# A change to a kernel

A Trainium2 kernel in raw Bass. Each change is traced through the code before it is run; then its result is given, and at the end why.

## The inputs

From the reference program:

~~~python
kernel_name = 'mk_vit_tower_cls_d1_tok_img1024_r4_aed929'
~~~

The reference program's inputs, by name, type and shape:

~~~text
x: float32 [32, 3, 96, 96]
cls_tok: float32 [1, 1, 256]
L0_tok_w: float32 [256, 768]
L0_tok_b: float32 [256]
L0_tok_cls_token: float32 [256]
L0_tok_pos: float32 [37, 256]
L0_attn_mask: int32 [2, 512]
L0_attn_Wq: float32 [256, 256]
L0_attn_Wk: float32 [256, 256]
L0_attn_Wv: float32 [256, 256]
L0_attn_gq: float32 [16]
L0_attn_bq: float32 [16]
L0_attn_gk: float32 [16]
L0_attn_bk: float32 [16]
L0_attn_Wo: float32 [256, 256]
L0_attn_bo: float32 [256]
L0_ffn_ln_gamma: float32 [256]
L0_ffn_ln_beta: float32 [256]
L0_ffn_abel_w: float32 [256, 256]
L0_ffn_abel_b: float32 [256]
L0_ffn_moe_gate_w: float32 [256, 8]
L0_ffn_moe_gate_b: float32 [8]
L0_ffn_ew1: float32 [8, 256, 512]
L0_ffn_eb1: float32 [8, 512]
L0_ffn_ew2: float32 [8, 512, 256]
L0_ffn_eb2: float32 [8, 256]
L0_ffn_gens: float32 [3, 256, 256]
L0_ffn_gc_w: float32 [512, 1]
L0_ffn_gc_b: float32 [1]
~~~

## The kernel

This version passes the check below. Parts that the changes do not touch are left out, as marked.

~~~python
from contextlib import ExitStack
import concourse.bass as bass
import numpy as np
from concourse import mybir
B, SEQ, D = 32, 38, 256
IPT = 3
T = IPT * SEQ
NT = -(-B // IPT)
TLAST = B * SEQ - (NT - 1) * T
FK = 6
NH, HD = 16, 16
VW = HD + 1
E, HID = 8, 512
NS = (2 * B * SEQ + E * 127) // 128
PW = D + E
EPS = 1e-5
NEG = -1e30
G = 3
# ... lines 19 to 32 stand in the diff
    ctx = ExitStack()
    with ctx:
        def sb(name, width, dt=fp32):
            return ctx.enter_context(nc.sbuf_tensor(name, [128, width], dt))
        def sem(name):
            return ctx.enter_context(nc.semaphore(name))
        xs_dram = nc.dram_tensor("xs_rows", (NS * 128, D), fp32, kind="Internal").ap()
        ys_dram = nc.dram_tensor("ys_rows", (NS * 128, D), fp32, kind="Internal").ap()
        patch_sb = sb("patch_sb", 4 * FK * T)
        wtok_sb = sb("wtok_sb", FK * D)
        wqkv_sb = sb("wqkv_sb", 2 * 3 * D)
# ... lines 44 to 49 stand in the diff
        con_sb = sb("con_sb", NCONST)
        idb_sb = sb("idb_sb", T, bf16)
        maskb_sb = sb("maskb_sb", T, bf16)
        h_sb = sb("h_sb", NT * D)
        hb_sb = sb("hb_sb", NT * D)
        h1_sb = sb("h1_sb", NT * D)
        qk_sb = sb("qk_sb", NT * 2 * D)
        v_sb = sb("v_sb", NT * NH * VW)
        stage_sb = sb("stage_sb", 2 * D)
# ... lines 59 to 65 stand in the diff
        attT_sb = sb("attT_sb", 2 * T)
        mv_sb = sb("mv_sb", 2 * NT)
        mv2_sb = sb("mv2_sb", 2 * NT)
        ss_sb = sb("ss_sb", NT * 2 * NH)
        half_sb = sb("half_sb", 1)
        r1_sb = sb("r1_sb", NT)
        rr_sb = sb("rr_sb", 6 * NT)
        mx_sb = sb("mx_sb", NH)
        rc_sb = sb("rc_sb", NH)
# ... lines 75 to 83 left out
            return t_[0:T, ds(k * w, w)]
        b2_sb = p_sb[:, 0:E * D]
        y_sb = p_sb[:, E * D:E * D + G * 512]
        yT_sb = wtok_sb
        b1_sb = qk_sb[:, 0:E * HID]
# ... lines 89 to 99 stand in the diff
        YT = [yT_sb[:, n * 512:(n + 1) * 512] for n in range(G)]
        hid_sb, hidT_sb = sq_sb, stage_sb
        zero_sb = h1_sb[:, 0:NS * D // 4]
        rt_sb = sq_sb[:, 0:8 * E * NT]
        cmp_sb = pT_sb[:, 0:NS * E]
        wc_sb = pT_sb[:, 256:256 + 4 * NH]
# ... lines 106 to 109 left out
        xs_sb, xsT_sb = qn_sb[:, 0:2 * D], qn_sb[:, 2 * D:4 * D]
        ys_sb = pT_sb
        bank = [ctx.enter_context(nc.psum_tensor(f"bank{n}", [128, 512], fp32)) for n in range(8)]
        d_tok = [sem(f"d_tok{k}") for k in range(FK)]
        d_con, d_qkv, d_w, d_exp = sem("d_con"), sem("d_qkv"), sem("d_w"), sem("d_exp")
        d_patch = [sem(f"d_patch{n}") for n in range(4)]
        d_zero, d_b, d_gen, d_scat = sem("d_zero"), sem("d_b"), sem("d_gen"), sem("d_scat")
        d_xs = [sem("d_xs0"), sem("d_xs1")]
        d_ys_c1 = [sem("d_ys0_c1"), sem("d_ys1_c1")]
        d_gather = [sem(f"d_gather{n}") for n in range(NT)]
        d_out = sem("d_out")
        consts_set, zero_set, half_set = sem("consts_set"), sem("zero_set"), sem("half_set")
        dve_chain, pool_chain = sem("dve_chain"), sem("pool_chain")
        embedded, h_added_cr = sem("embedded"), sem("h_added_cr")
        stats1, rstd1, hb_set = sem("stats1"), sem("rstd1"), sem("hb_set")
        w_centred, xh_set, xh_turned, xT_set_cr = sem("w_centred"), sem("xh_set"), sem("xh_turned"), sem("xT_set_cr")
        qk_made, v_made, qk_squared_cr, v_kept_cr, ss_set_cr = (
# ... lines 127 to 132 stand in the diff
        h1_stats, rstd2 = sem("h1_stats"), sem("rstd2")
        zs_set, z_turned, zT_set_cr, pre_made, pre_kept_cr = (
            sem("zs_set"), sem("z_turned"), sem("zT_set_cr"), sem("pre_made"), sem("pre_kept_cr"))
        top_set, idx_set, abel_set = sem("top_set"), sem("idx_set"), sem("abel_set")
        onehot_set, ranked, slots_set, experts_set = sem("onehot_set"), sem("ranked"), sem("slots_set"), sem("experts_set")
        gap_set, ratio_set, resid_set, abelw_set = sem("gap_set"), sem("ratio_set"), sem("resid_set"), sem("abelw_set")
        n_part, n_max, n_scaled, v_staged = sem("n_part"), sem("n_max"), sem("n_scaled"), sem("v_staged")
        x_made, x_kept, x_turned, x_evac, p_made, y_set = (
            sem("x_made"), sem("x_kept"), sem("x_turned"), sem("x_evac"), sem("p_made"), sem("y_set"))
        var_set, root_set = sem("var_set"), sem("root_set")
        z_bounded = sem("z_bounded")
        poly_set, stats_done = sem("poly_set"), sem("stats_done")
        s_made, s_kept_cr, s_turned, s_evac = sem("s_made"), sem("s_kept_cr"), sem("s_turned"), sem("s_evac")
        e_made, e_kept, e_turned, e_evac = sem("e_made"), sem("e_kept"), sem("e_turned"), sem("e_evac")
        xs_turned, xsT_set, hid_made, hid_biased_cr, gelu_set = (
            sem("xs_turned"), sem("xsT_set"), sem("hid_made"), sem("hid_biased_cr"), sem("gelu_set"))
        hid_turned_c1, hidT_set_c1, ys_made, ys_set_cr = sem("hid_turned_c1"), sem("hidT_set_c1"), sem("ys_made"), sem("ys_set_cr")
        m1_set, moe_set, moe_turned, moeT_set, rot_made, rot_kept, z_set = (
            sem("m1_set"), sem("moe_set"), sem("moe_turned"), sem("moeT_set"), sem("rot_made"), sem("rot_kept"), sem("z_set"))
        gexp_set, gate_set, diff_set, out_set = sem("gexp_set"), sem("gate_set"), sem("diff_set"), sem("out_set")
        ident = con_sb[:, K_ID:K_ID + 128]
        identT = con_sb[0:T, K_ID:K_ID + T]
        def col(c):
            return col_sb[:, c:c + 1]
        def pairs(eng, step, n):
# ... lines 158 to 183 stand in the diff
        def _(sp):
            sp.sem_inc(d_ys_c1[0], 16)
            sp.sem_inc(d_ys_c1[1], 16)
            sp.dma_start(patch_sb[:, 0:FK * T], patches[0]).then_inc(d_patch[0], 16)
            for k in range(FK):
                sp.dma_start(wtok_sb[:, k * D:(k + 1) * D], w_tok[:, k * D:(k + 1) * D]).then_inc(d_tok[k], 16)
            for t in range(1, 4):
                sp.dma_start(patch_sb[:, t * FK * T:(t + 1) * FK * T], patches[t]).then_inc(d_patch[t], 16)
            sp.dma_start(con_sb[:, :], consts).then_inc(d_con, 16)
            sp.dma_start(wqkv_sb[:, :], w_qkv).then_inc(d_qkv, 16)
            for t in range(4, NT):
                sp.wait_ge(embedded, t - 3)
                s = t % 4
                sp.dma_start(patch_sb[:, s * FK * T:(s + 1) * FK * T], patches[t]).then_inc(d_patch[s], 16)
            sp.dma_start(wo_sb[:, :], w_o).then_inc(d_w, 16)
            sp.dma_start(wpre_sb[:, :], w_pre).then_inc(d_w, 16)
            sp.wait_ge(zero_set, 1)
            zview = xs_dram.rearrange("(p a) d -> p (a d)", p=128)
            ZW = NS * D // 4
# ... lines 203 to 214 stand in the diff
            def store(j, s):
                sp.wait_ge(ys_set_cr, j + 3)
                sp.dma_start(ys_dram[ds(j * 128, 128), :], ys_sb[:, s * D:(s + 1) * D]).then_inc(d_ys_c1[s], 16)
            def slot_step(j, s):
                sp.wait_ge(xs_turned, j + 3)
                load(j + 4, s)
                store(j, s)
            sp.wait_ge(d_scat, 16 * 2 * NT)
            load(0, 0)
            load(1, 1)
            sp.wait_ge(y_set, G)
            sp.dma_start(b1_sb, b1.broadcast_to([128, E * HID])).then_inc(d_b, 16)
            for j in range(2):
                sp.wait_ge(xs_turned, j + 1)
                load(j + 2, j)
            pairs(sp, slot_step, NS - 4)
            for j in range(NS - 4, NS):
                store(j, j % 2)
            def out_tile(t):
                sp.wait_ge(out_set, t + 1)
                sp.dma_start(out[ds(t * T, T), :], h1_sb[0:T, ds(t * D, D)]).then_inc(d_out, 16)
            with sp.Fori(0, NT - 1) as t:
                out_tile(t)
            sp.wait_ge(out_set, NT)
            sp.dma_start(out[(NT - 1) * T:B * SEQ, :], h1_sb[0:TLAST, (NT - 1) * D:NT * D]).then_inc(d_out, 16)
            sp.wait_ge(d_out, 16 * NT)
        @block.gpsimd
        def _(pool):
# ... lines 243 to 251 left out
            def rstd_of(a, b, count):
# ... lines 253 to 255 left out
                pool.tensor_tensor(r1_sb[0:T, a:b], r1_sb[0:T, a:b], half_sb[0:T, :].broadcast_to([T, b - a]),
                                   ALU.pow).then_inc(rstd1, 1)
            rstd_of(0, 8, 8)
            rstd_of(8, NT, NT)
# ... lines 260 to 277 stand in the diff
                m2 = mv2_sb[0:T, 2 * a:2 * b].rearrange("p (t c) -> p t c", c=2)[:, :, 0]
                half = half_sb[0:T, :].broadcast_to([T, b - a])
                R = [rr_sb[0:T, n * NT + a:n * NT + b] for n in range(5)]
                link(pool.tensor_scalar(R[0], v2, EPS, None, ALU.add))
                link(pool.tensor_scalar(R[1], R[0], EPS, None, ALU.mult))
# ... lines 283 to 285 left out
                link(pool.tensor_tensor(R[2], m2, R[1], ALU.mult))
                link(pool.tensor_scalar(R[2], R[2], -1.0, None, ALU.mult))
                link(pool.tensor_tensor(R[3], m2, R[0], ALU.mult))
                link(pool.tensor_scalar(R[3], R[3], -1.0, None, ALU.mult))
# ... lines 290 to 314 left out
        def _(act):
            act.dma_start(row_sb[:, :], rows).then_inc(d_con, 16)
            act.dma_start(col_sb[:, :], cols).then_inc(d_con, 16)
            act.sem_inc(xT_set_cr, 2)
            act.sem_inc(qk_squared_cr, 2)
            act.sem_inc(evac_cr, 2)
            act.sem_inc(zT_set_cr, 2)
            act.sem_inc(hidT_set_c1, 1)
            def keep_xT(t, s):
                act.wait_ge(xh_turned, t + 1)
                nc.scalar.activation(xT_sb[:, s * 2 * T:(s + 1) * 2 * T], bank[s][:, 0:2 * T], ACT.Copy).then_inc(xT_set_cr, 1)
            def qkv_step(t, s, more=True):
# ... lines 327 to 329 left out
                nc.scalar.activation(qk_sb[0:T, ds(t * 2 * D, 2 * D)], bank[4 + s][0:T, :], ACT.Copy)
                act.wait_ge(ss_set_cr, t + 1)
                nc.scalar.activation(sq_sb[0:T, s * 2 * D:(s + 1) * 2 * D], bank[4 + s][0:T, :], ACT.Square).then_inc(qk_squared_cr, 1)
            act.wait_ge(d_con, 48)
            keep_xT(0, 0)
            def root(n):
                a, b = (0, 8 * 2 * NH) if n == 0 else (8 * 2 * NH, NT * 2 * NH)
                act.wait_ge(var_set, n + 1)
                nc.scalar.activation(newton_sb[0:T, a:b], ss_sb[0:T, a:b], ACT.Sqrt).then_inc(root_set, 1)
            pairs(act, qkv_step, 8)
            root(0)
            qkv_step(NT - 3, 0)
# ... lines 342 to 356 stand in the diff
                nc.scalar.activation(p, p, ACT.Exp).then_inc(probs_set, 1)
            def keep_pT(u, b, g):
                act.wait_ge(turned, u + 1)
                nc.scalar.activation(pT_sb[0:T, (g % 2) * 4 * T:(g % 2 + 1) * 4 * T], bank[b][0:T, 0:4 * T], ACT.Copy).then_inc(evac_cr, 1)
            def keep_attT(u, b):
# ... lines 362 to 370 stand in the diff
                    keep_attT(*u["A"])
                keep_pT(*u["P2"], 2)
                keep_pT(*u["P3"], 3)
# ... lines 374 to 381 stand in the diff
            keep_attT(*LAST_USE)
            act.wait_ge(rstd2, 1)
            def stage_z(t, s):
                nc.scalar.activation(stage_sb[0:T, s * D:(s + 1) * D], h1_sb[0:T, ds(t * D, D)], ACT.Identity,
                                     scale=rr_sb[0:T, ds(NT + t, 1)], bias=rr_sb[0:T, ds(2 * NT + t, 1)]).then_inc(zs_set, 1)
            def keep_zT(t, s):
                act.wait_ge(z_turned, t + 1)
                for c in range(2):
                    last = nc.scalar.activation(xT_sb[:, (2 * s + c) * T:(2 * s + c + 1) * T], bank[s][:, c * T:(c + 1) * T],
                                                ACT.Identity, scale=col(C_GAM + c), bias=col(C_BET + c))
# ... lines 392 to 402 left out
            pairs(act, pre_step, NT - 3)
# ... lines 404 to 408 left out
            nc.scalar.activation(h1_sb[0:T, :].rearrange("p (t d) -> p t d", d=D),
                                 v_sb[0:T, 0:NT * PW].rearrange("p (t d) -> p t d", d=PW)[:, :, 0:D], ACT.Gelu).then_inc(abel_set, 1)
            x = 0
            for dst, b0 in ((A2, 5), (A3, 2), (A4, 5)):
                for n in range(G):
                    x += 1
                    act.wait_ge(x_made, x)
                    nc.scalar.activation(dst[n], bank[b0 + n][:, :], ACT.Copy).then_inc(x_kept, 1)
            act.wait_ge(slots_set, 2)
            for n in range(G):
                act.wait_ge(x_turned, n + 1)
                nc.scalar.activation(A4T[n], bank[n % 2][:, :], ACT.Copy).then_inc(x_evac, 1)
            squarings = act.value_load(nrmi_sb[0:1, 2:3], min_val=SQUARINGS, max_val=20)
            with act.Fori(0, squarings) as j:
                for n in range(G):
                    act.wait_ge(s_turned, 3 * j + n + 1)
                    nc.scalar.activation(YT[n], bank[n][:, :], ACT.Copy).then_inc(s_evac, 1)
# ... lines 426 to 435 left out
            def slot_step(j, s, ahead=2):
                act.wait_ge(hid_turned_c1, j + 2)
                nc.scalar.activation(hidT_sb[:, :], bank[0][:, :], ACT.Copy).then_inc(hidT_set_c1, 1)
# ... lines 439 to 448 left out
            for n in range(2):
                act.wait_ge(e_turned, n + 1)
                nc.scalar.activation(YT[n], bank[4 + 2 * n][:, :], ACT.Copy).then_inc(e_evac, 1)
            def weigh(t):
# ... lines 453 to 456 left out
                nc.scalar.activation(sq_sb[0:n, s * D:(s + 1) * D], qk_sb[0:n, t * D:(t + 1) * D], ACT.Copy,
                                     scale=wt_sb[0:n, 2 * NT + t:2 * NT + t + 1]).then_inc(m1_set, 1)
            def keep_moeT(t):
                s = t % 2
                act.wait_ge(moe_turned, t + 1)
                nc.scalar.activation(xT_sb[:, s * 2 * T:(s + 1) * 2 * T], bank[s][:, 0:2 * T], ACT.Copy).then_inc(moeT_set, 1)
            def gate_exp(t):
                n = real(t)
                act.wait_ge(z_bounded, t + 1)
                nc.scalar.activation(z_sb[0:n, 2 * NT + t:2 * NT + t + 1], z_sb[0:n, NT + t:NT + t + 1], ACT.Exp,
                                     scale=-1.0).then_inc(gexp_set, 1)
# ... lines 468 to 475 left out
        def _(dve):
# ... lines 477 to 485 left out
            dve.sem_inc(h1_added_c1, 1)
            dve.wait_ge(d_con, 48)
            nc.vector.memset(z_sb[:, :], 0.0)
            nc.vector.tensor_copy(idb_sb[0:T, :], identT).then_inc(consts_set, 1)
            nc.vector.tensor_copy(maskb_sb[0:T, :], con_sb[0:T, K_MASK:K_MASK + T]).then_inc(consts_set, 1)
            link(nc.vector.tensor_tensor(row_sb[0:T, R_BASE:R_BASE + D], row_sb[0:T, R_BASE:R_BASE + D], row_sb[0:T, R_POS:R_POS + D], ALU.add))
            def stats(src, t):
                nc.vector.bn_stats(stat_sb[0:T, ds(6 * t, 6)], src[0:T, ds(t * D, D)]).then_inc(stats_done, 1)
# ... lines 494 to 505 left out
            def aggregate(dst, a, b, before, done):
                for t in range(a, b):
                    dve.wait_ge(stats_done, before + t + 1)
                    nc.vector.bn_aggr(dst[0:T, 2 * t:2 * t + 2], stat_sb[0:T, 6 * t:6 * t + 6]).then_inc(done, 1)
            aggregate(mv_sb, 0, 8, 0, stats1)
            dve.wait_ge(d_qkv, 16)
            for k in range(2):
# ... lines 513 to 516 left out
                nc.vector.tensor_tensor(w3, w3, m.unsqueeze(2).broadcast_to([128, 2 * NH, HD]), ALU.add).then_inc(w_centred, 1)
# ... lines 518 to 524 left out
            def norm_x(t, s):
                nc.vector.tensor_scalar(stage_sb[0:T, s * D:(s + 1) * D], h_sb[0:T, ds(t * D, D)],
                                        mv_sb[0:T, ds(2 * t, 1)], r1_sb[0:T, ds(t, 1)], ALU.subtract, ALU.mult).then_inc(xh_set, 1)
            def qkv_step(t, s, more=True):
# ... lines 529 to 533 left out
                nc.vector.tensor_copy(v[:, :, 0:HD], bank[2 + s][0:T, 0:D].rearrange("p (h d) -> p h d", d=HD)).then_inc(v_kept_cr, 1)
# ... lines 535 to 538 left out
            def variance(n):
                a, b = (0, 8 * 2 * NH) if n == 0 else (8 * 2 * NH, NT * 2 * NH)
                dve.wait_ge(ss_set_cr, (8 if n == 0 else NT) + 2)
                nc.vector.tensor_scalar(ss_sb[0:T, a:b], ss_sb[0:T, a:b], 1.0 / HD, EPS, ALU.mult, ALU.add).then_inc(var_set, 1)
            def newton(n):
                a, b = (0, 8 * 2 * NH) if n == 0 else (8 * 2 * NH, NT * 2 * NH)
                v, r = ss_sb[0:T, a:b], newton_sb[0:T, a:b]
                u = newton_sb[0:T, NT * 2 * NH + a:NT * 2 * NH + b]
                dve.wait_ge(root_set, n + 1)
                link(nc.vector.reciprocal(r, r))
                link(nc.vector.tensor_tensor(u, r, r, ALU.mult))
                link(nc.vector.tensor_tensor(u, u, v, ALU.mult))
                link(nc.vector.tensor_scalar(u, u, -0.5, 1.5, ALU.mult, ALU.add))
                link(nc.vector.tensor_tensor(v, r, u, ALU.mult))
# ... lines 553 to 555 left out
            pairs(dve, qkv_step, 8)
            variance(0)
            qkv_step(NT - 3, 0)
            newton(0)
            qkv_step(NT - 2, 1, False)
            qkv_step(NT - 1, 0, False)
            variance(1)
# ... lines 563 to 571 stand in the diff
                    for b in range(2):
                        sc = bank[4 + 2 * hf + b][0:T, 0:4 * T].rearrange("p (n m) -> p n m", n=4)
                        h0 = (2 * hf + b) * 4
                        last = nc.vector.tensor_reduce(mx_sb[0:T, h0:h0 + 4], sc, AX.X, ALU.max)
                    last.then_inc(max_set, 1)
                    dve.wait_ge(max_set, 2 * t + hf + 1)
                    for b in range(2):
                        sc = bank[4 + 2 * hf + b][0:T, 0:4 * T].rearrange("p (n m) -> p n m", n=4)
                        h0 = (2 * hf + b) * 4
                        p = p_sb[0:T, (s * NH + h0) * T:(s * NH + h0 + 4) * T].rearrange("p (n m) -> p n m", n=4)
                        last = nc.vector.tensor_tensor(p, sc, mx_sb[0:T, h0:h0 + 4].unsqueeze(2).broadcast_to([T, 4, T]), ALU.subtract)
                    last.then_inc(shifted_cr, 1)
            def add_output(t):
                dve.wait_ge(wo_made, t + 1)
                nc.vector.tensor_tensor(h1_sb[0:T, ds(t * D, D)], bank[3][0:T, 0:D], hb_sb[0:T, ds(t * D, D)],
                                        ALU.add).then_inc(h1_added_c1, 1)
            def attn_step(t, s):
# ... lines 589 to 604 stand in the diff
                dve.wait_ge(rc_set, t + 1)
                nc.vector.tensor_tensor(att_sb[0:T, s * D:(s + 1) * D].rearrange("p (h d) -> p h d", d=HD), pv[:, :, 0:HD],
                                        rc_sb[0:T, :].unsqueeze(2).broadcast_to([T, NH, HD]), ALU.mult).then_inc(att_set_c1, 1)
                if isinstance(t, int) and t == 8:
                    column_sums()
                if isinstance(t, int) and t == 9:
# ... lines 611 to 617 left out
            def scale_generators():
                dve.wait_ge(n_max, 1)
                link(nc.vector.tensor_scalar(nrm_sb[:, 8:9], nrm_sb[:, 7:8], 1.0 / THETA, None, ALU.mult))
# ... lines 621 to 623 left out
                link(nc.vector.tensor_scalar(nrmi_sb[:, 3:4], nrmi_sb[:, 2:3], -1.0, 127.0, ALU.mult, ALU.add))
                link(nc.vector.tensor_scalar(nrm_sb[:, 9:10].bitcast(i32), nrmi_sb[:, 3:4], 23, None, ALU.logical_shift_left))
                link(nc.vector.tensor_scalar(nrm_sb[:, 10:11], nrm_sb[:, 8:9], EXPM_LIMIT / THETA, 3e38, ALU.is_ge, ALU.mult))
                link(nc.vector.tensor_scalar(nrm_sb[:, 10:11], nrm_sb[:, 10:11], 1e10, None, ALU.mult))
                link(nc.vector.tensor_tensor(nrm_sb[:, 11:12], nrm_sb[:, 10:11], nrm_sb[:, 10:11], ALU.subtract))
                link(nc.vector.tensor_tensor(nrm_sb[:, 12:13], nrm_sb[:, 9:10], nrm_sb[:, 11:12], ALU.add))
                for m in (a_sb, aT_sb[:, :]):
# ... lines 631 to 642 stand in the diff
            dve.wait_ge(rstd2, 1)
            def pre_step(t, s):
                h1 = h1_sb[0:T, ds(t * D, D)]
                nc.vector.tensor_scalar(h_sb[0:T, ds(t * D, D)], h1, mv2_sb[0:T, ds(2 * t, 1)], rr_sb[0:T, ds(NT + t, 1)],
                                        ALU.subtract, ALU.mult)
                nc.vector.tensor_scalar(hb_sb[0:T, ds(t * D, D)], h1, rr_sb[0:T, ds(4 * NT + t, 1)], rr_sb[0:T, ds(3 * NT + t, 1)],
                                        ALU.mult, ALU.add)
                dve.wait_ge(pre_made, t + 1)
                nc.vector.tensor_tensor(v_sb[0:T, ds(t * PW, PW)], bank[2 + s][0:T, 0:PW], row_sb[0:T, R_PRE:R_PRE + PW],
                                        ALU.add).then_inc(pre_kept_cr, 1)
            pairs(dve, pre_step, NT - 1)
            pre_step(NT - 1, 0)
            dve.wait_ge(pre_kept_cr, NT + 2)
            for t in range(NT):
                nc.vector.max(top_sb[0:T, t * 8:(t + 1) * 8], v_sb[0:T, t * PW + D:(t + 1) * PW]).then_inc(top_set, 1)
            for t in range(NT):
                dve.wait_ge(top_set, t + 1)
                nc.vector.max_index(idx_sb[0:T, t * 8:(t + 1) * 8], top_sb[0:T, t * 8:(t + 1) * 8],
                                    v_sb[0:T, t * PW + D:(t + 1) * PW]).then_inc(idx_set, 1)
# ... lines 662 to 664 left out
            nc.vector.tensor_tensor(wt_sb[0:T, 0:NT], top3[:, :, 1], top3[:, :, 0], ALU.subtract).then_inc(gap_set, 1)
# ... lines 666 to 704 left out
            nc.vector.tensor_tensor(wt_sb[0:T, 3 * NT:4 * NT], wt_sb[0:T, NT:2 * NT], wt_sb[0:T, 2 * NT:3 * NT],
                                    ALU.mult).then_inc(resid_set, 1)
# ... lines 707 to 742 left out
            with dve.Fori(0, squarings) as j:
                for n in range(G):
                    dve.wait_ge(s_made, 3 * j + n + 1)
                    nc.vector.scalar_tensor_tensor(out=Y[n], in0=Y[n], scalar=2.0, in1=bank[5 + n][:, :],
                                                   op0=ALU.mult, op1=ALU.add).then_inc(s_kept_cr, 1)
# ... lines 748 to 776 left out
            def combine(t):
# ... lines 778 to 781 left out
                nc.vector.scalar_tensor_tensor(out=qn_sb[0:n, s * D:(s + 1) * D], in0=qk_sb[0:n, (NT + t) * D:(NT + t + 1) * D],
                                               scalar=wt_sb[0:n, 3 * NT + t:3 * NT + t + 1], in1=sq_sb[0:n, s * D:(s + 1) * D],
                                               op0=ALU.mult, op1=ALU.add).then_inc(moe_set, 1)
            def rotated(t):
# ... lines 786 to 788 left out
                nc.vector.tensor_tensor(mo, bank[2 + s][0:n, 0:D], qn_sb[0:n, s * D:(s + 1) * D], ALU.add).then_inc(rot_kept, 1)
                dve.wait_ge(rot_kept, t + 1)
                nc.vector.tensor_tensor_reduce(att_sb[0:n, s * D:(s + 1) * D], mo, row_sb[0:n, R_GW + D:R_GW + 2 * D], 1.0,
                                               z_sb[0:n, t:t + 1], ALU.mult, ALU.add, z_sb[0:n, NT + t:NT + t + 1]).then_inc(z_set, 1)
# ... lines 793 to 795 left out
            def result(t):
# ... lines 797 to 799 left out
                nc.vector.tensor_tensor(mo, mo, o, ALU.subtract).then_inc(diff_set, 1)
# ... lines 801 to 804 left out
                nc.vector.scalar_tensor_tensor(out=o, in0=mo, scalar=g, in1=hb_sb[0:n, t * D:(t + 1) * D],
                                               op0=ALU.mult, op1=ALU.add).then_inc(out_set, 1)
# ... lines 807 to 815 left out
        def _(pe):
# ... lines 817 to 833 left out
            def turn_two(dst, src):
                for c in range(2):
                    last = nc.tensor.transpose(dst[:, c * T:(c + 1) * T], src[:, c * 128:(c + 1) * 128], identT)
# ... lines 837 to 854 left out
                last.then_inc(v_made, 1)
            pe.wait_ge(w_centred, 2)
            turn_x(0, 0)
            pairs(pe, qkv_step, NT - 1)
# ... lines 859 to 885 stand in the diff
                for n in range(4):
                    h0 = (s * NH + 4 * g + n) * T
                    last = nc.tensor.transpose(bank[b][0:T, n * T:(n + 1) * T], p_sb[0:T, h0:h0 + T], identT)
                last.then_inc(turned, 1)
            def values(t, s, g, u, b):
                pe.wait_ge(evac_cr, u + 3)
                if g == 0:
# ... lines 893 to 899 stand in the diff
                last.then_inc(pv_made, 1)
            def turn_att(t, s, u, b):
                pe.wait_ge(att_set_c1, t + 2)
                pe.wait_ge(evac_cr, u + 1)
                turn_two(bank[b], att_sb[0:T, s * D:(s + 1) * D]).then_inc(turned, 1)
            def output(t, u, b):
                pe.wait_ge(evac_cr, u + 3)
                pe.wait_ge(h1_added_c1, t + 1)
                for k in range(2):
                    last = nc.tensor.matmul(bank[3][0:T, 0:D], attT_sb[:, k * T:(k + 1) * T], wo_sb[:, k * D:(k + 1) * D],
# ... lines 910 to 920 stand in the diff
                    turn_att(t - 1, 1 - s, *u["A"])
                values(t, s, 0, *u["P0"])
                turn_probs(t, s, 2, *u["P2"])
                values(t, s, 1, *u["P1"])
                if "A" in u:
                    output(t - 1, *u["A"])
# ... lines 927 to 935 stand in the diff
            def turn_z(t, s):
                pe.wait_ge(zs_set, t + 1)
                pe.wait_ge(zT_set_cr, t + 1)
                turn_two(bank[s], stage_sb[0:T, s * D:(s + 1) * D]).then_inc(z_turned, 1)
            def pre_step(t, s, more=True):
# ... lines 941 to 944 left out
                for k in range(2):
                    last = nc.tensor.matmul(bank[2 + s][0:T, 0:PW], xT_sb[:, (2 * s + k) * T:(2 * s + k + 1) * T],
                                            wpre_sb[:, k * PW:(k + 1) * PW], start=(k == 0), stop=(k == 1))
                last.then_inc(pre_made, 1)
            turn_z(0, 0)
            pairs(pe, pre_step, NT - 1)
            pre_step(NT - 1, 0, False)
            def rank():
                pe.wait_ge(onehot_set, 1)
                L = E * NT
                for b, k in ((0, K_LOW), (1, K_ONE)):
                    last = nc.tensor.matmul(bank[b][0:T, 0:L], con_sb[0:T, k:k + T], rt_sb[0:T, 2 * L:3 * L], start=True, stop=True)
                last.then_inc(ranked, 1)
            def product(dst, xT, y):
# ... lines 959 to 970 left out
            for n in range(G):
                product(bank[5 + n], AT[n], A[n]).then_inc(x_made, 1)
# ... lines 973 to 987 left out
            for m in range(2):
                for n in range(G):
                    pe.wait_ge(x_evac, n + 1)
                    pe.wait_ge(poly_set, G * m + n + 1)
                    product(bank[(2, 5)[m] + n], A4T[n], poly[n]).then_inc(p_made, 1)
# ... lines 993 to 1001 left out
            pe.wait_ge(d_exp, 32)
# ... lines 1003 to 1081 left out
def _constants():
    con = np.zeros((128, NCONST), np.float32)
    p = np.arange(128)
    con[:, K_ID:K_ID + 128] = np.eye(128)
    q, m = np.meshgrid(np.arange(T), np.arange(T), indexing="ij")
    con[:T, K_MASK:K_MASK + T] = np.where((q // SEQ == m // SEQ) & (m <= q), 0.0, NEG)
    con[:, K_LOW:K_LOW + 128] = p[:, None] < p[None, :]
    con[:, K_ONE:K_ONE + 128] = 1.0
    con[:, K_IOTA:K_IOTA + 32] = np.arange(32)
    con[TLAST:, K_INV + NT - 1] = 100.0
    con[:, K_SEG:K_SEG + E * NT] = (np.arange(E * NT) % NT != 0)
    return con
def kernel(x, cls_tok, L0_tok_w, L0_tok_b, L0_tok_cls_token, L0_tok_pos, L0_attn_mask, L0_attn_Wq, L0_attn_Wk, L0_attn_Wv,
           L0_attn_gq, L0_attn_bq, L0_attn_gk, L0_attn_bk, L0_attn_Wo, L0_attn_bo, L0_ffn_ln_gamma, L0_ffn_ln_beta,
# ... lines 1096 to 1099 left out
    f32 = np.float32
    P = 16
    x = np.asarray(x)
    C, W = x.shape[1], x.shape[2] // P
    patches = x.reshape(B, C, W, P, W, P).transpose(0, 2, 4, 1, 3, 5).reshape(B, W * W, C * P * P)
    tok = np.zeros((NT * IPT, SEQ, C * P * P), f32)
# ... lines 1106 to 1116 stand in the diff
    for n in range(IPT):
        r = n * SEQ
        rows[r, R_BASE:R_BASE + D] = np.asarray(cls_tok).reshape(D)
        rows[r + 1, R_BASE:R_BASE + D] = L0_tok_cls_token
        rows[r + 2:r + SEQ, R_BASE:R_BASE + D] = L0_tok_b
        rows[r + 1:r + SEQ, R_POS:R_POS + D] = L0_tok_pos
    rows[:, R_BO:R_BO + D] = L0_attn_bo
    rows[:, R_PRE:R_PRE + D] = L0_ffn_abel_b
# ... lines 1125 to 1130 stand in the diff
        "w_tok": _rows_to_partitions(np.asarray(L0_tok_w).T),
        "w_qkv": _rows_to_partitions(np.concatenate([L0_attn_Wq, L0_attn_Wk, L0_attn_Wv]).T),
        "w_o": _rows_to_partitions(np.asarray(L0_attn_Wo).T),
        "w_pre": _rows_to_partitions(np.concatenate([L0_ffn_abel_w, L0_ffn_moe_gate_w], axis=1)),
        "w1": _rows_to_partitions(L0_ffn_ew1),
        "w2": _rows_to_partitions(L0_ffn_ew2),
        "b1": np.asarray(L0_ffn_eb1).reshape(1, E * HID),
        "b2": np.asarray(L0_ffn_eb2).reshape(1, E * D),
        "gens": _rows_to_partitions(gens),
        "gens_t": _rows_to_partitions(gens.transpose(0, 2, 1)),
        "cols": cols, "rows": rows, "consts": _constants(),
    }
    nc = bacc.Bacc("TRN2", target_bir_lowering=False, num_devices=1)
    arrays = {f"in_{k}": np.ascontiguousarray(v) for k, v in arrays.items()}
# ... lines 1145 to 1149 left out
~~~

## The check

Each version is built for the chip and then run in the instruction-level simulator with its race detector on. The run must end, and the outputs must be finite and agree with the reference within bounds. A version can fail by a data race, a semaphore race, a deadlock, NaN or inf, wrong values, a read of memory that it has not written, or a refusal by the build. The simulator fills memory that was never written with NaN and refuses most reads of bytes that still belong to an earlier tile.

## Change 1, to the kernel above

~~~diff
--- before.py
+++ after.py
@@ -19,14 +19,16 @@
 SQUARINGS = 4
 THETA = 1.7
 EXPM_LIMIT = 3.925724783138660 * 2.0 ** 17
-C_GQ, C_BQ, C_GK, C_BK, C_GAM, C_BET, C_EPS = 0, 1, 2, 4, 6, 8, 10
-NCOL = 12
+C_GAM, C_BET = 0, 2
+NCOL = 4
 R_BASE, R_POS, R_BO, R_PRE, R_GW, R_GCB = 0, D, 2 * D, 3 * D, 3 * D + PW, 5 * D + PW
-NROW = 5 * D + PW + 1
-K_ID, K_MASK, K_LOW, K_ONE, K_IOTA, K_INV, K_SEG, K_SEG8 = 0, 128, 256, 384, 512, 544, 566, 654
-NCONST = 664
+R_QK = R_GCB + 1
+NROW = R_QK + 4 * HD
+K_ID, K_MASK, K_LOW, K_ONE, K_IOTA, K_INV, K_SEG = 0, 128, 256, 384, 512, 544, 566
+NCONST = 654
 def vit_kernel(nc, patches, w_tok, w_qkv, w_o, w_pre, w1, w2, b1, b2, gens, gens_t,
                cols, rows, consts, out):
+    f32r = mybir.dt.float32r
     fp32, bf16, i32, u32 = mybir.dt.float32, mybir.dt.bfloat16, mybir.dt.int32, mybir.dt.uint32
     ALU, ACT, AX = mybir.AluOpType, mybir.ActivationFunctionType, mybir.AxisListType
     ds = bass.ds
@@ -44,6 +46,12 @@
         wo_sb = sb("wo_sb", 2 * D)
         wpre_sb = sb("wpre_sb", 2 * PW)
         w1_sb = sb("w1_sb", E * 2 * HID)
+        with ExitStack() as early:
+            def early_sb(name, width, dt):
+                return early.enter_context(nc.sbuf_tensor(name, [128, width], dt))
+            parts_sb = early_sb("parts_sb", 2 * 8 * D, f32r)
+            qkT_sb = early_sb("qkT_sb", 2 * 16 * T, f32r)
+            ident_r = early_sb("ident_r", T, f32r)
         w2_sb = sb("w2_sb", E * 4 * D)
         col_sb = sb("col_sb", NCOL)
         row_sb = sb("row_sb", NROW)
@@ -59,7 +67,7 @@
         xT_sb = sb("xT_sb", 2 * 2 * T)
         sq_sb = sb("sq_sb", 2 * 2 * D)
         qn_sb = sb("qn_sb", 2 * 2 * D)
-        qkT_sb = sb("qkT_sb", 2 * 6 * T)
+        spare_sb = sb("spare_sb", 2 * 512)
         p_sb = sb("p_sb", 2 * NH * T)
         pT_sb = sb("pT_sb", 2 * 4 * T)
         att_sb = sb("att_sb", 2 * D)
@@ -89,11 +97,21 @@
         a_sb, aT_sb = patch_sb[:, 0:G * 512], wqkv_sb
         keep_v_sb = sq_sb[:, 0:2 * NH * VW]
         newton_sb = p_sb[:, 0:2 * NT * 2 * NH]
+        gain_sb, shift_sb = wtok_sb[:, 0:2 * D], wtok_sb[:, 2 * D:4 * D]
+        def parts(s, k, low):
+            at = (2 * s + k) * 4 * D
+            p = parts_sb[0:T, at:at + 4 * D]
+            if k == 0:
+                return p.rearrange("p (h a b d) -> p h a b d", a=2, b=2, d=HD)[:, :, low, :, :]
+            return p.rearrange("p (h a b d) -> p h a b d", a=2, b=2, d=HD)[:, :, :, low, :]
+        def normed(s, k):
+            at = (2 * s + k) * D
+            return qn_sb[0:T, at:at + D].rearrange("p (h d) -> p h d", d=HD).unsqueeze(2).broadcast_to([T, NH, 2, HD])
         A2 = [qk_sb[:, n * 512:(n + 1) * 512] for n in range(G)]
         A3 = [qk_sb[:, (3 + n) * 512:(4 + n) * 512] for n in range(G)]
         A4 = [qk_sb[:, (6 + n) * 512:(7 + n) * 512] for n in range(G)]
-        poly = [qk_sb[:, 9 * 512:10 * 512], qk_sb[:, 10 * 512:11 * 512], qkT_sb[:, 0:512]]
-        A4T = [qkT_sb[:, 512:1024], sq_sb[:, 0:512], sq_sb[:, 512:1024]]
+        poly = [qk_sb[:, 9 * 512:10 * 512], qk_sb[:, 10 * 512:11 * 512], spare_sb[:, 0:512]]
+        A4T = [spare_sb[:, 512:1024], sq_sb[:, 0:512], sq_sb[:, 512:1024]]
         A = [a_sb[:, n * 512:(n + 1) * 512] for n in range(G)]
         AT = [aT_sb[:, n * 512:(n + 1) * 512] for n in range(G)]
         Y = [y_sb[:, n * 512:(n + 1) * 512] for n in range(G)]
@@ -127,6 +145,8 @@
             sem("qk_made"), sem("v_made"), sem("qk_squared_cr"), sem("v_kept_cr"), sem("ss_set_cr"))
         rstd_qk = sem("rstd_qk")
         qn_set, turned, evac_cr = sem("qn_set"), sem("turned"), sem("evac_cr")
+        gains_set, scaled_set, affine_set, high_set, low_set, idr_set = (
+            sem("gains_set"), sem("scaled_set"), sem("affine_set"), sem("high_set"), sem("low_set"), sem("idr_set"))
         scored, shifted_cr, max_set, probs_set = sem("scored"), sem("shifted_cr"), sem("max_set"), sem("probs_set")
         pv_made, rc_set, att_set_c1, wo_made, h1_added_c1 = (
             sem("pv_made"), sem("rc_set"), sem("att_set"), sem("wo_made"), sem("h1_added"))
@@ -158,26 +178,28 @@
             with eng.Fori(0, n // 2) as i:
                 step(2 * i, 0)
                 step(2 * i + 1, 1)
-        def uses(t):
+        QK = ["Q0", "Q1", "K0", "K1"]
+        def names_of(t):
             known = isinstance(t, int)
-            names = ["T"] * (not known or t <= NT - 3) + ["P0", "P1"] + ["A"] * (not known or t > 0) + ["P2", "P3"]
-            if known:
-                first = 2 + sum(len(uses(n)) for n in range(t)) if t else 2
-            else:
-                first = 6 * t + 1
-            return {name: (first + n, (first + n) % 2 if known else (1 + n) % 2) for n, name in enumerate(names)}
-        LAST_USE = (6 * NT - 1, 1)
+            return (QK if not known or t <= NT - 3 else []) + ["P0", "P1"] + (["A"] if not known or t > 0 else []) + ["P2", "P3"]
+        def first_use(t):
+            if isinstance(t, int):
+                return 8 + sum(len(names_of(n)) for n in range(t))
+            return 9 * t + 7
+        def uses(t, s):
+            odd = first_use(t) % 2 if isinstance(t, int) else (s + 1) % 2
+            return {name: (first_use(t) + n, (odd + n) % 2) for n, name in enumerate(names_of(t))}
+        LAST_USE = (first_use(NT), first_use(NT) % 2)
         def real(t):
             return T if t < NT - 1 else TLAST
         def last_tile(t):
             return isinstance(t, int) and t == NT - 1
         def attn_tiles(eng, step):
             step(0, 0)
-            step(1, 1)
-            with eng.Fori(1, 4) as i:
-                step(2 * i, 0)
+            with eng.Fori(0, 3) as i:
                 step(2 * i + 1, 1)
-            for t in range(8, NT):
+                step(2 * i + 2, 0)
+            for t in range(7, NT):
                 step(t, t % 2)
         block = ctx.enter_context(nc.Block())
         @block.sync
@@ -203,12 +225,12 @@
             for n in range(4):
                 sp.dma_start(zview[:, n * ZW:(n + 1) * ZW], zero_sb).then_inc(d_zero, 16)
             sp.dma_start(w1_sb[:, :], w1).then_inc(d_exp, 16)
-            sp.dma_start(w2_sb[:, :], w2).then_inc(d_exp, 16)
             sp.wait_ge(embedded, NT)
             sp.dma_start(a_sb, gens).then_inc(d_gen, 16)
             sp.wait_ge(v_made, NT)
             sp.dma_start(aT_sb[:, :], gens_t).then_inc(d_gen, 16)
             sp.wait_ge(h1_added_c1, NT + 1)
+            sp.dma_start(w2_sb[:, :], w2).then_inc(d_exp, 16)
             sp.dma_start(b2_sb, b2.broadcast_to([128, E * D])).then_inc(d_b, 16)
             def load(j, s):
                 sp.dma_start(xs_sb[:, s * D:(s + 1) * D], xs_dram[ds(j * 128, 128), :]).then_inc(d_xs[s], 16)
@@ -260,18 +282,39 @@
             bo = row_sb[0:T, R_BO:R_BO + D].unsqueeze(1).broadcast_to([T, NT, D])
             pool.tensor_tensor(hb_sb[0:T, :].rearrange("p (t d) -> p t d", d=D),
                                h_sb[0:T, :].rearrange("p (t d) -> p t d", d=D), bo, ALU.add).then_inc(hb_set, 1)
+            for n in range(2):
+                for at, dst in ((R_QK, gain_sb), (R_QK + 2 * HD, shift_sb)):
+                    v = row_sb[0:T, at + n * HD:at + (n + 1) * HD].unsqueeze(1).broadcast_to([T, NH, HD])
+                    pool.tensor_copy(dst[0:T, n * D:(n + 1) * D].rearrange("p (h d) -> p h d", d=HD), v).then_inc(gains_set, 1)
+            pool.wait_ge(gains_set, 4)
+            def affine(t, s):
+                qk = qn_sb[0:T, s * 2 * D:(s + 1) * 2 * D]
+                pool.wait_ge(qn_set, t + 1)
+                pool.tensor_tensor(qk, qk, gain_sb[0:T, :], ALU.mult).then_inc(scaled_set, 1)
+                pool.wait_ge(scaled_set, t + 1)
+                pool.tensor_tensor(qk, qk, shift_sb[0:T, :], ALU.add).then_inc(affine_set, 1)
             def stage_v(t, s):
                 pool.tensor_copy(keep_v_sb[0:T, s * NH * VW:(s + 1) * NH * VW], v_sb[0:T, ds(t * NH * VW, NH * VW)]).then_inc(v_staged, 1)
-            def stage_step(t, s):
+            def pool_step(t, s):
+                if not isinstance(t, int) or t <= NT - 5:
+                    affine(t + 4, s)
                 pool.wait_ge(pv_made, 4 * t + 4)
                 stage_v(t + 2, s)
+            affine(0, 0)
+            affine(1, 1)
             pool.wait_ge(ss_set_cr, NT + 2)
             stage_v(0, 0)
             stage_v(1, 1)
-            pairs(pool, stage_step, 8)
+            affine(2, 0)
+            affine(3, 1)
+            pool_step(0, 0)
+            with pool.Fori(0, 3) as i:
+                pool_step(2 * i + 1, 1)
+                pool_step(2 * i + 2, 0)
+            pool_step(7, 1)
             pool.wait_ge(n_part, 1)
             pool.partition_all_reduce(nrm_sb[:, 7:8], nrm_sb[:, 6:7], 128, bass.bass_isa.ReduceOp.max).then_inc(n_max, 1)
-            stage_step(NT - 3, 0)
+            pool_step(8, 0)
             def rstd_pair(a, b, count):
                 pool.wait_ge(h1_stats, count)
                 v2 = mv2_sb[0:T, 2 * a:2 * b].rearrange("p (t c) -> p t c", c=2)[:, :, 1]
@@ -342,15 +385,14 @@
             qkv_step(NT - 2, 1)
             qkv_step(NT - 1, 0, False)
             root(1)
-            def keep_qkT(u, s, b):
+            def high(t, s):
+                act.wait_ge(affine_set, t + 1)
+                nc.scalar.activation(parts(s, 0, 0), normed(s, 0), ACT.Copy)
+                nc.scalar.activation(parts(s, 1, 0), normed(s, 1), ACT.Copy).then_inc(high_set, 1)
+            def keep_qkT(u, s, b, quarter):
                 act.wait_ge(turned, u + 1)
-                qT = qkT_sb[:, s * 6 * T:s * 6 * T + 2 * T]
-                kT = qkT_sb[:, s * 6 * T + 2 * T:(s + 1) * 6 * T].rearrange("p (c j m) -> p c j m", c=2, j=2)
-                nc.scalar.activation(qT, bank[b][:, 0:2 * T], ACT.Identity, scale=col(C_GQ), bias=col(C_BQ))
-                for j in range(2):
-                    last = nc.scalar.activation(kT[:, :, j, :], bank[b][:, 2 * T:4 * T].rearrange("p (c m) -> p c m", c=2),
-                                                ACT.Identity, scale=col(C_GK + j), bias=col(C_BK + j))
-                last.then_inc(evac_cr, 1)
+                nc.scalar.activation(qkT_sb[:, (4 * s + quarter) * 4 * T:(4 * s + quarter + 1) * 4 * T],
+                                     bank[b][:, 0:4 * T].bitcast(f32r), ACT.Copy).then_inc(evac_cr, 1)
             def exp_half(t, s, hf):
                 act.wait_ge(shifted_cr, 2 * t + hf + 3)
                 p = p_sb[0:T, (s * NH + hf * 8) * T:(s * NH + hf * 8 + 8) * T]
@@ -362,9 +404,12 @@
                 act.wait_ge(turned, u + 1)
                 nc.scalar.activation(attT_sb[:, :], bank[b][:, 0:2 * T], ACT.Copy).then_inc(evac_cr, 1)
             def attn_step(t, s):
-                u = uses(t)
-                if "T" in u:
-                    keep_qkT(*u["T"][0:1], s, u["T"][1])
+                u = uses(t, s)
+                if not isinstance(t, int) or t <= NT - 4:
+                    high(t + 3, 1 - s)
+                for n, name in enumerate(QK):
+                    if name in u:
+                        keep_qkT(u[name][0], s, u[name][1], n)
                 keep_pT(*u["P0"], 0)
                 keep_pT(*u["P1"], 1)
                 if "A" in u:
@@ -374,8 +419,12 @@
                 if not last_tile(t):
                     exp_half(t + 1, 1 - s, 0)
                     exp_half(t + 1, 1 - s, 1)
-            keep_qkT(0, 0, 0)
-            keep_qkT(1, 1, 1)
+            act.wait_ge(idr_set, 1)
+            for t in range(3):
+                high(t, t % 2)
+                if t < 2:
+                    for n in range(4):
+                        keep_qkT(4 * t + n, t, n % 2, n)
             exp_half(0, 0, 0)
             exp_half(0, 0, 1)
             attn_tiles(act, attn_step)
@@ -563,9 +612,15 @@
             dve.wait_ge(d_zero, 16 * 4)
             dve.wait_ge(hb_set, 1)
             def norm_qk(t, s):
+                if not isinstance(t, int) or t >= 2:
+                    dve.wait_ge(low_set, t - 1)
                 r = ss_sb[0:T, ds(t * 2 * NH, 2 * NH)].unsqueeze(2).broadcast_to([T, 2 * NH, HD])
                 nc.vector.tensor_tensor(qn_sb[0:T, s * 2 * D:(s + 1) * 2 * D].rearrange("p (g d) -> p g d", d=HD),
                                         qk_sb[0:T, ds(t * 2 * D, 2 * D)].rearrange("p (g d) -> p g d", d=HD), r, ALU.mult).then_inc(qn_set, 1)
+            def low(t, s):
+                dve.wait_ge(high_set, t + 1)
+                nc.vector.tensor_tensor(parts(s, 0, 1), normed(s, 0), parts(s, 0, 0), ALU.subtract)
+                nc.vector.tensor_tensor(parts(s, 1, 1), normed(s, 1), parts(s, 1, 0), ALU.subtract).then_inc(low_set, 1)
             def shift(t, s):
                 for hf in range(2):
                     dve.wait_ge(scored, 2 * t + hf + 1)
@@ -589,16 +644,18 @@
                 first = isinstance(t, int) and t < 1
                 if not last_tile(t):
                     if not first:
-                        dve.wait_ge(turned, 6 * t + 1)
+                        dve.wait_ge(turned, first_use(t))
                     shift(t + 1, 1 - s)
                 if not first:
-                    if not isinstance(t, int) or t >= 2:
-                        dve.wait_ge(h1_added_c1, t)
                     add_output(t - 1)
-                    if not isinstance(t, int) or t >= 2:
-                        stats(h1_sb, t - 2)
+                if not isinstance(t, int) or t <= NT - 5:
+                    norm_qk(t + 4, s)
+                if not first:
+                    dve.wait_ge(h1_added_c1, t + 1)
                 if not isinstance(t, int) or t <= NT - 4:
-                    norm_qk(t + 3, 1 - s)
+                    low(t + 3, 1 - s)
+                if not first:
+                    stats(h1_sb, t - 1)
                 dve.wait_ge(pv_made, 4 * t + 4)
                 pv = bank[2][0:T, 0:NH * VW].rearrange("p (h d) -> p h d", d=VW)
                 nc.vector.reciprocal(rc_sb[0:T, :], pv[:, :, HD]).then_inc(rc_set, 1)
@@ -631,12 +688,16 @@
                     nc.vector.tensor_scalar(m, m, nrm_sb[:, 12:13], None, ALU.mult).then_inc(n_scaled, 1)
             norm_qk(0, 0)
             norm_qk(1, 1)
+            nc.vector.tensor_copy(ident_r[0:T, :], identT).then_inc(idr_set, 1)
             newton(1)
+            low(0, 0)
+            norm_qk(2, 0)
+            low(1, 1)
+            norm_qk(3, 1)
             shift(0, 0)
-            norm_qk(2, 0)
+            low(2, 0)
             attn_tiles(dve, attn_step)
             add_output(NT - 1)
-            stats(h1_sb, NT - 2)
             dve.wait_ge(h1_added_c1, NT + 1)
             stats(h1_sb, NT - 1)
             aggregate(mv2_sb, 8, NT, NT, h1_stats)
@@ -859,27 +920,26 @@
             qkv_step(NT - 1, 0, False)
             pe.wait_ge(consts_set, 2)
             pe.wait_ge(d_w, 32)
-            def turn_qk(t, s, u, b):
-                pe.wait_ge(qn_set, t + 1)
+            def turn_qk(t, s, u, b, quarter):
+                if quarter == 0:
+                    pe.wait_ge(low_set, t + 1)
                 pe.wait_ge(evac_cr, u + 1)
-                for c in range(4):
-                    last = nc.tensor.transpose(bank[b][:, c * T:(c + 1) * T], qn_sb[0:T, s * 2 * D + c * 128:s * 2 * D + (c + 1) * 128], identT)
+                for n in range(4):
+                    at = s * 8 * D + (4 * quarter + n) * 8 * HD
+                    last = nc.tensor.transpose(bank[b][:, n * T:(n + 1) * T].bitcast(f32r), parts_sb[0:T, at:at + 8 * HD], ident_r[0:T, :])
                 last.then_inc(turned, 1)
             mask4 = maskb_sb[0:T, :].unsqueeze(1).broadcast_to([T, 4, T])
-            def scores(t, s, evacuated):
-                pe.wait_ge(evac_cr, evacuated)
-                q0, k0 = s * 6 * T, s * 6 * T + 2 * T
-                for hf in range(2):
-                    pe.wait_ge(shifted_cr, 2 * t + hf + 1)
-                    for r in (2 * hf, 2 * hf + 1):
-                        nc.tensor.matmul(bank[4 + r][0:T, 0:4 * T], idb_sb[0:T, :], mask4, start=True, stop=False, skip_group_check=True)
-                    for c in range(2):
-                        for r in (2 * hf, 2 * hf + 1):
-                            last = nc.tensor.matmul(bank[4 + r][0:T, c * 2 * T:(c + 1) * 2 * T],
-                                                    qkT_sb[32 * r:32 * r + 32, q0 + c * T:q0 + (c + 1) * T],
-                                                    qkT_sb[32 * r:32 * r + 32, k0 + c * 2 * T:k0 + (c + 1) * 2 * T],
-                                                    start=False, stop=True, skip_group_check=True)
-                    last.then_inc(scored, 1)
+            def scores(t, s, hf):
+                pe.wait_ge(shifted_cr, 2 * t + hf + 1)
+                for b in (4 + 2 * hf, 5 + 2 * hf):
+                    nc.tensor.matmul(bank[b][0:T, 0:4 * T], idb_sb[0:T, :], mask4, start=True, stop=False, skip_group_check=True)
+                for n in range(8):
+                    h = 8 * hf + n
+                    rows = slice(64 * (h % 2), 64 * (h % 2) + 64)
+                    q0, k0 = (16 * s + h // 2) * T, (16 * s + 8 + h // 2) * T
+                    last = nc.tensor.matmul(bank[4 + 2 * hf + n % 2][0:T, (n // 2) * T:(n // 2 + 1) * T], qkT_sb[rows, q0:q0 + T],
+                                            qkT_sb[rows, k0:k0 + T], start=False, stop=True, skip_group_check=True)
+                last.then_inc(scored, 1)
             def turn_probs(t, s, g, u, b):
                 pe.wait_ge(probs_set, 2 * t + g // 2 + 1)
                 pe.wait_ge(evac_cr, u + 1)
@@ -893,7 +953,7 @@
                     pe.wait_ge(att_set_c1, t + 1)
                     pe.wait_ge(v_staged, t + 1)
                 for n in range(4):
-                    h = 8 * (n // 2) + 2 * g + n % 2
+                    h = 8 * (g // 2) + 2 * n + g % 2
                     v0 = (s * NH + h) * VW
                     last = nc.tensor.matmul(bank[2][0:T, h * VW:(h + 1) * VW], pT_sb[0:T, ((g % 2) * 4 + n) * T:((g % 2) * 4 + n + 1) * T],
                                             keep_v_sb[0:T, v0:v0 + VW], start=True, stop=True, skip_group_check=True)
@@ -910,11 +970,14 @@
                                             start=(k == 0), stop=(k == 1))
                 last.then_inc(wo_made, 1)
             def attn_step(t, s):
-                u = uses(t)
-                if "T" in u:
-                    turn_qk(t + 2, s, *u["T"])
-                if not last_tile(t):
-                    scores(t + 1, 1 - s, 4 if isinstance(t, int) and t == 0 else 6 * t + 3)
+                u = uses(t, s)
+                for hf in range(2):
+                    if QK[2 * hf] in u:
+                        turn_qk(t + 2, s, *u[QK[2 * hf]], 2 * hf)
+                        turn_qk(t + 2, s, *u[QK[2 * hf + 1]], 2 * hf + 1)
+                    if not last_tile(t):
+                        pe.wait_ge(evac_cr, 8 + 2 if isinstance(t, int) and t == 0 else first_use(t) - 2)
+                        scores(t + 1, 1 - s, hf)
                 turn_probs(t, s, 0, *u["P0"])
                 turn_probs(t, s, 1, *u["P1"])
                 if "A" in u:
@@ -927,9 +990,12 @@
                 turn_probs(t, s, 3, *u["P3"])
                 values(t, s, 2, *u["P2"])
                 values(t, s, 3, *u["P3"])
-            turn_qk(0, 0, 0, 0)
-            turn_qk(1, 1, 1, 1)
-            scores(0, 0, 3)
+            for t in range(2):
+                for n in range(4):
+                    turn_qk(t, t, 4 * t + n, n % 2, n)
+            pe.wait_ge(evac_cr, 4 + 2)
+            scores(0, 0, 0)
+            scores(0, 0, 1)
             attn_tiles(pe, attn_step)
             turn_att(NT - 1, 0, *LAST_USE)
             output(NT - 1, *LAST_USE)
@@ -1106,11 +1172,6 @@
     tok[:B, 2:] = patches
     tok = tok.reshape(NT, T, FK, 128).transpose(0, 3, 2, 1).reshape(NT, 128, FK * T)
     cols = np.zeros((128, NCOL), f32)
-    even = (np.arange(128) // HD) % 2 == 0
-    cols[:, C_GQ], cols[:, C_BQ] = np.tile(L0_attn_gq, 8), np.tile(L0_attn_bq, 8)
-    for j, mine in enumerate((even, ~even)):
-        cols[mine, C_GK + j] = np.tile(L0_attn_gk, 8)[mine]
-        cols[mine, C_BK + j] = np.tile(L0_attn_bk, 8)[mine]
     cols[:, C_GAM:C_GAM + 2] = np.asarray(L0_ffn_ln_gamma).reshape(2, 128).T
     cols[:, C_BET:C_BET + 2] = np.asarray(L0_ffn_ln_beta).reshape(2, 128).T
     rows = np.zeros((128, NROW), f32)
@@ -1125,6 +1186,7 @@
     rows[:, R_PRE + D:R_PRE + PW] = L0_ffn_moe_gate_b
     rows[:, R_GW:R_GW + 2 * D] = np.asarray(L0_ffn_gc_w).reshape(2 * D)
     rows[:, R_GCB] = np.asarray(L0_ffn_gc_b)
+    rows[:, R_QK:R_QK + 4 * HD] = np.concatenate([L0_attn_gq, L0_attn_gk, L0_attn_bq, L0_attn_bk])
     gens = np.asarray(L0_ffn_gens)
     arrays = {
         "patches": tok,
~~~

### Trace

1. Hunks in order.
- Constants: `cols` loses gq/gk; `R_QK` adds 64 columns to `rows`; `NCONST` 654; `f32r` named.
- `early` scope: `parts_sb` (4096), `qkT_sb` (3648), `ident_r` (114), all f32r, released before `w2_sb` is allocated.
- `spare_sb` (1024) replaces the old `qkT_sb` for `poly[2]`, `A4T[0]`.
- `gain_sb`, `shift_sb` alias `wtok_sb[:, 0:1024]`; views `parts`, `normed`.
- Six new semaphores.
- `names_of`, `first_use`, `uses(t, s)`, `LAST_USE`, new `attn_tiles` split.
- SP: `w2_sb` load moves after `h1_added_c1 >= NT + 1`.
- Pool: gain/shift copies, `affine`, `pool_step`.
- ACT: `high`, `keep_qkT` by quarter, new prologue.
- DVE: `norm_qk` wait, `low`, reordered `attn_step`, `ident_r` copy.
- PE: f32r `turn_qk`, `scores` per half, new `h` in `values`, new prologue.
- Host: `rows[:, R_QK:...]` holds gq, gk, bq, bk.

2. Space and aliasing. T = 114, NT = 11. The early tensors take 7858 words; `w2_sb` takes 8·4·256 = 8192. They fit inside the bytes `w2_sb` gets, so `col_sb` is not overlapped. Growth elsewhere is negative (1024 against 1368 words). Does the `w2` DMA overwrite live early tiles? It waits for `h1_added_c1 >= 12`, that is `add_output(10)`, which waits on `wo_made` 11, after every PE read of `parts_sb`, `qkT_sb`, `ident_r`. The ACT and DVE accesses precede those PE reads through `high_set`, `low_set`, `evac_cr`. `pe.wait_ge(d_exp, 32)` still covers both loads. Instructions name the early tensors after their scope has closed; the Trainium skill does not say how the builder treats that.

3. `gain_sb` over `wtok_sb`. Are the embedding matmuls finished? The Pool copies follow `rstd_of(8, NT, NT)`, whose statistics need all 11 embeddings added; its wait is in left-out lines. Reads come after `pool.wait_ge(gains_set, 4)`. Layout [gq×16, gk×16] and [bq×16, bk×16] matches q then k in `qn_sb`.

4. Use numbers. Names per tile: t=0 has 8, t=1..8 have 9, t=9, 10 have 5. `first_use`: 8, 16, 25, …, t=8: 79, t=9: 88, t=10: 93, t=11: 98. The formula 9t+7 gives 16 at t=1 and 79 at t=8, in agreement. Its parity is (t+1)%2 = (s+1)%2, and the loop passes s=1 for odd t. `LAST_USE` = (98, 0). ACT and PE both walk Q0, Q1, K0, K1, P0, P1, A, P2, P3, so `turned` and `evac_cr` count alike; `evac_cr` is 2 + evacuations, and use u gives u+3.

5. Split arithmetic. Per head, q blocks are [hi, hi, lo, lo] (`low` indexes a), k blocks [hi, lo, hi, lo] (`low` indexes b). The 64-row dot gives hi·hi + hi·lo + lo·hi + lo·lo = q·k. Transpose chunk `4*quarter + n` of 128 columns holds two heads; chunks 0–7 are q, 8–15 are k, landing at `(16 s + chunk) * T`. `scores` reads chunk h//2 and 8 + h//2, rows 64·(h%2): correct. Even heads go to bank 4+2hf, odd to 5+2hf, so the two row tiles write different banks, as the Trainium skill page "TensorE: Matmul & The Clock Gate" lays out for row tiles. Position 4g+n holds head 8(g//2) + 2n + g%2, which is the new `h` in `values`. f32r operands have even counts and are produced as f32r; the Trainium skill does not say more about f32r transposes.

6. `qn_sb` slot reuse. `norm_qk(t)` waits `low_set >= t-1`, so `low(t-2)` and, through `high_set`, `high(t-2)` and `affine(t-2)` are done. DVE issues `low(t-2)` earlier in every case: `low(0)` before `norm_qk(2)`, `low(t+2)` in step t-1 before `norm_qk(t+4)`. Closed.

7. `parts_sb` reuse: `high(t+3, 1-s)` overwrites the slot read by `turn_qk(t+1)`. In ACT step t it follows `keep_qkT` for those uses in step t-1, each with `wait_ge(turned, u+1)`. In the prologue `high(2, 0)` follows the keeps of uses 0–3. `low(t+3)` follows `high_set`. Ordered.

8. `qkT_sb` read: does `scores(t+1)` wait for K1 of tile t+1? At t=0 the wait is `evac_cr >= 10`, uses 0–7. For t≥1, K1 of step t-1 has u = first_use(t-1)+3 and needs first_use(t-1)+6. t=1: needs 14, waits 16-2 = 14. t=2: needs 22, waits 23. t=9: needs 85, waits 86. The prologue wait of 6 covers uses 0–3.

9. `qkT_sb` write: `keep_qkT` for tile t+2 overwrites slot s, read by `scores(t)` in PE step t-1. It waits on `turned` from a later PE transpose; the Trainium skill page "PSUM — Partial Sum Buffer" states that matmuls start and complete in program order. At t=0, `scores(0, 0, ·)` precedes `turn_qk(2)`. Closed.

10. `shift(t+1)` overwrites `p_sb` slot 1-s, read by `turn_probs(t-1)`. P3 of step t-1 is u = first_use(t)-1, so `turned >= first_use(t)` is exact: 16, 88, 93. Banks 4–7 keep the `shifted_cr >= 2t+hf+1` wait.

11. Cycles. PE step t: K0 (u0+2) needs `evac_cr >= u0+3`, the ACT keep of Q0, which comes after `high(t+3)`, needing `affine(t+3)`. That sits at the top of `pool_step(t-1)`, after `pv_made >= 4t-4` and `norm_qk(t+3)` of DVE step t-1, which needs `shift(t)` and `add_output(t-2)`, both from PE step t-1. No loop. PE `turn_qk(t+2)` needs `low(t+2)` from DVE step t-1, reachable likewise. Prologue: `high(2)` needs `affine(2)`, after `ss_set_cr >= 13` and `norm_qk(2)`; `high(3)` in ACT step 0 needs `norm_qk(3)`, after `low(1)`, before `shift(0)`. ACT's `high(2)` precedes `exp_half(0)` and needs neither scores nor shift. `root(1)` precedes `act.wait_ge(idr_set, 1)`, and the copy precedes `newton(1)`; the ACT wait carries `ident_r` to PE via `high_set`, `low_set`.

12. Pool tail. `pool_step` 0–6 give `affine(4..10)`: 11 in all, matching `high` 0–10 and `low` 0–10. `n_part` comes from `column_sums()` at DVE step 8, needing `pv_made >= 36`, needing `v_staged >= 9`, given by `pool_step(6)`. `stage_v(10)` follows the reduce, as before.

13. Do the new `norm_qk(t+4)` reads of `ss_sb` follow `newton(1)`? Tile 8 onward is read from step 4, and `newton` ends in `link`. `norm_qk(0..3)` use the part from `newton(0)`.

14. Removed wait `h1_added_c1 >= t` before `add_output`. `stats(h1_sb, t-1)` now follows `wait_ge(h1_added_c1, t+1)`: after `add_output(t-1)` the count is 1 + t. Stats 0–9 in steps 1–10, plus 10 at the end: 11, so dropping `stats(NT-2)` is right, and each of 0–9 arrives earlier than before. Step 8, the first with a left-out aggregate possible, holds stats 0–7.

15. DVE neighbours. `low` reads `parts(s, k, 0)` from ACT and writes the disjoint `low=1` view; both SBUF inputs start at partition 0. The two `high` writes are disjoint. Access patterns have three free dims.

16. No certain fault appears. The riskiest new accesses are the `w2_sb` load over the early tiles, closed by `sp.wait_ge(h1_added_c1, NT + 1)`, and the slot reuse closed by `dve.wait_ge(low_set, t - 1)`. The remaining risk is a build rule on f32r operands or released tensors. The forecast is a pass.

Verdict before the run: it passes the check (chance of passing: 66 in 100).

### Result

The version passed the check.

## Why change 1 passed

A near version failed with a data race:

~~~text
PsumBankConflict: PSUM bank conflict (core 0): PE WRITE(bank4) and the earlier PE WRITE(bank4) both use PSUM bank 4, partitions 0-31, and nothing orders them: the earlier instruction is PE instruction #167 and engine PE is only synchronized with PE instructions through #156. PSUM collision: two Tensor Engine matmuls from different row tiles (stationary operands at SBUF partitions 0 and 64, tiling mode 64x128) write the same PSUM bank quadrant (partitions 0-113 and 0-113) without ordering. The PE array runs different row tiles of one tiling mode concurrently; on trn2 this is NRT error 1004 (PSUM_COLLISION) at 4 or more fp32 columns per matmul and silently wrong sums at 1-2 columns.
[cut]
~~~

From that version to this one:

~~~diff
--- before.py
+++ after.py
@@ -938,5 +938,5 @@
                     rows = slice(64 * (h % 2), 64 * (h % 2) + 64)
                     q0, k0 = (16 * s + h // 2) * T, (16 * s + 8 + h // 2) * T
-                    last = nc.tensor.matmul(bank[4 + h // 4][0:T, (h % 4) * T:(h % 4 + 1) * T], qkT_sb[rows, q0:q0 + T],
+                    last = nc.tensor.matmul(bank[4 + 2 * hf + n % 2][0:T, (n // 2) * T:(n // 2 + 1) * T], qkT_sb[rows, q0:q0 + T],
                                             qkT_sb[rows, k0:k0 + T], start=False, stop=True, skip_group_check=True)
                 last.then_inc(scored, 1)
@@ -954,5 +954,5 @@
                     pe.wait_ge(v_staged, t + 1)
                 for n in range(4):
-                    h = 4 * g + n
+                    h = 8 * (g // 2) + 2 * n + g % 2
                     v0 = (s * NH + h) * VW
                     last = nc.tensor.matmul(bank[2][0:T, h * VW:(h + 1) * VW], pT_sb[0:T, ((g % 2) * 4 + n) * T:((g % 2) * 4 + n + 1) * T],
~~~

The most fragile place is the score matmul. `rows = slice(64 * (h % 2), 64 * (h % 2) + 64)` alternates consecutive heads between two row tiles, at SBUF partitions 0 and 64.

The deciding rule is on the Trainium skill page "PSUM — Partial Sum Buffer": different row tiles cannot access one bank at once, and software must synchronize them. The message agrees, giving error 1004 at 4 or more fp32 columns; these outputs are 114 wide.

The near version wrote `bank[4 + h // 4]`, which puts heads 0 to 3 into bank 4 from both row tiles with no wait between them. That matches "stationary operands at SBUF partitions 0 and 64". The pair is likely heads 0 and 1.

This version writes `bank[4 + 2 * hf + n % 2]`. Since `h % 2` equals `n % 2`, the head matmuls into banks 4 and 6 read only rows 0–63, and those into banks 5 and 7 only rows 64–127. The original kernel had the same protection: `bank[4 + r]` for rows `32 * r`.

The new layout puts head `8 * (g // 2) + 2 * n + g % 2` at position 4g + n, and `values` uses that `h`. Keeping `h = 4 * g + n` there would mismatch heads (not run). The chip is not run.

The trace in hindsight. No step that bears on the result is false, but the wait of 93 listed in step 10 is never issued, because `if not last_tile(t):` skips it at tile 10. Step 5 decided it: "the two row tiles write different banks". It cited the TensorE page, while the collision rule is stated on the PSUM page. Step 16 left this access out of its riskiest list.

Some steps rested on unseen lines or a guess:
- Step 2 assumed that `w2_sb` takes the released bytes.
- Step 3 relied on the wait inside `rstd_of`.
- Step 13's "`newton` ends in `link`" is followed by left-out lines.
- Step 14 guessed at an aggregate in step 8.

The result settles that the build accepts the f32r transposes and the tensors named after their scope closed. It settles nothing about the chip.

To carry over. When a change slices the stationary operand of neighbouring matmuls at different start partitions, list the PSUM bank of each row tile and check that no bank quadrant gets writes from two row tiles of one tiling mode without a wait or an explicit drain. Then check that the readers use the new head order.
